# A change to a kernel

A Trainium2 kernel in raw Bass. Each change is traced through the code before it is run; then its result is given, and at the end why.

## The inputs

The reference program's inputs, by name, type and shape:

~~~text
x: float32 [32, 64, 256]
ctx_2048: float32 [32, 64, 256]
mask_BxS2_bk0: bool [32, 64]
g_xattn: float32 [2]
g_ffn: float32 [2]
L0_xattn_Wh: float32 [2, 128, 128]
L0_xattn_wg_w: float32 [256, 256]
L0_xattn_wo_w: float32 [256, 256]
L0_xattn_gn_gamma: float32 [256]
L0_xattn_gn_beta: float32 [256]
L0_ffn_gate_w: float32 [32, 256]
L0_ffn_bias_corr: float32 [32]
L0_ffn_up_w: float32 [32, 128, 256]
L0_ffn_down_w: float32 [32, 256, 128]
L0_ffn_shared_up_w: float32 [512, 256]
L0_ffn_shared_down_w: float32 [256, 512]
L1_ffn_w_gate: float32 [1024, 256]
L1_ffn_w_up: float32 [1024, 256]
L1_ffn_w_down: float32 [256, 1024]
L1_ffn_ln_weight: float32 [1024]
~~~

## The kernel

This version passes the check below. Parts that the changes do not touch are left out, as marked.

~~~python
from contextlib import ExitStack
import concourse.bass as bass
import numpy as np
from concourse import mybir
F32 = mybir.dt.float32
F16 = mybir.dt.float16
BF16 = mybir.dt.bfloat16
U32 = mybir.dt.uint32
I32 = mybir.dt.int32
U8 = mybir.dt.uint8
ALU = mybir.AluOpType
ACT = mybir.ActivationFunctionType
AX = mybir.AxisListType
P = 128
B, S, D = 32, 64, 256
T = B * S
NT = T // P
NP = NT // 2
K = D // P
H, HD = 2, 128
E, G, TOPG, TOPK, CAP = 32, 8, 4, 4, 128
HS = 512
NHS = HS // P
I = 1024
NI = I // P
# ... lines 26 to 31 stand in the diff
RA, RA_MASK = 25, 22
RA_STARTS = (0, 1, 2, 6, 7, 9, 11, 12, 13, 14, 15, 17, 19, 20, 21, 23, 24)
RB = 17
RB_STARTS = (0, 2, 4, 6)
class Item:
    def __init__(self, c, j=None):
        self.c, self.j, self.slot = c, j, c % 2
    def at(self, per=1, plus=0):
        if self.j is None:
            return self.c * per + plus
        assert self.c * per + plus >= 0
        return self.j * (2 * per) + (self.c * per + plus)
    def below(self, n):
        return self.j is None and self.c < n
def run_steps(eng, n, stages):
    top = max(lag for lag, _ in stages)
    first = top + 2
    turns = 0
    def step(t):
        for lag, stage in stages:
# ... lines 52 to 62 left out
def slot_free(done, i, per=1):
    return [] if i.below(2) else [(done, i.at(per, -per))]
def free(done, i, per=1, plus=0):
    return [] if i.below(1) else [(done, i.at(per, plus))]
# ... lines 67 to 70 left out
def build(nc, a, out):
    with ExitStack() as ctx:
        def sb(name, shape, dt=F32):
            return ctx.enter_context(nc.sbuf_tensor(name, shape, dt))
        def sem(name):
            return ctx.enter_context(nc.semaphore(name))
        psum = ctx.enter_context(nc.psum_tensor("psum", [P, 8, 512], F32))
        xn_dram = nc.dram_tensor("xn_dram", (T, D), F32, kind="Internal").ap()
        ye_dram = nc.dram_tensor("ye_dram", (E * CAP, D), F32, kind="Internal").ap()
        ident = sb("ident", [P, P])
# ... lines 81 to 87 left out
        sel = sb("sel", [2, P], BF16)
        mhalf = sb("mhalf", [P, 4])
        mround = sb("mround", [P, 1])
# ... lines 91 to 109 left out
        wdown = sb("wdown", [P, 1])
# ... lines 111 to 114 left out
        ctx_all = sb("ctx_all", [P, NT, D])
        ctxT_all = sb("ctxT_all", [P, K, T])
# ... lines 117 to 119 left out
        gath = big[:, 0, :].rearrange("p (s r d) -> p s r d", s=2, r=8)
        wraw = big[:, :, :].rearrange("p a n -> p (a n)")[:, 2 * NT * D - 3 * K * I:].rearrange("p (w n) -> p w n", w=3)
        bn = sb("bn", [P, 2, 2, 6])
        mv = sb("mv", [P, 2, 2, 2])
        ve = sb("ve", [P, 2, 2])
        rs = sb("rs", [P, 2, 2])
        sh = sb("sh", [P, 2, 2])
        bnx = sb("bnx", [P, 2, 2, 6])
        mvx = sb("mvx", [P, 2, 2, 2])
        vex = sb("vex", [P, 2, 2])
        rsx = sb("rsx", [P, 2, 2])
        shx = sb("shx", [P, 2, 2])
        xn = sb("xn", [P, 2, 2, D])
        xnT = sb("xnT", [P, 2, K, 2 * P])
        zr = sb("zr", [P, 2, 2, D])
        tr = sb("tr", [P, 2, K, 2 * P])
# ... lines 136 to 168 left out
        wk_all = sb("wk_all", [P, NT, TOPK])
        dst_all = sb("dst_all", [P, NT, TOPK], I32)
# ... lines 171 to 173 left out
        h2T = tr
        yr = rh[:, :, 0:2 * D].rearrange("p s (t d) -> p s t d", t=2)
# ... lines 176 to 178 left out
        psumr = sb("psumr", [P, 2, 2])
        prec = sb("prec", [P, 2, 2])
# ... lines 181 to 207 stand in the diff
        c_ctx = sem("ctx_in")
        c_w2 = sem("phase2_weights_in")
        c_w3 = sem("expert_weights_in")
        c_w4 = sem("ffn_weights_in")
# ... lines 212 to 219 stand in the diff
        gram_ps, gram_sb = sem("gram_ps"), sem("gram_sb")
        st1, rs1, xh1 = sem("stats1"), sem("rstd1"), sem("normed1")
# ... lines 222 to 225 left out
        am, at, bd = sem("a_matrix"), sem("a_transposed"), sem("a_blocks")
# ... lines 227 to 235 left out
        t3 = [sem(f"xe_transposed{e}") for e in range(2)]
        xeT3, u3, hr3 = sem("xeT_copied"), sem("h_ready"), sem("h_relu")
# ... lines 238 to 250 stand in the diff
        wait_values = {e.engine: [e.alloc_register(f"wait_value{n}") for n in range(4)]
                       for e in (nc.scalar, nc.vector, nc.gpsimd)}
        def hold(eng, *waits):
            waits = [(s, v) for s, v in waits if not isinstance(v, int) or v > 0]
            if eng.engine in wait_values and any(not isinstance(v, int) for _, v in waits):
                regs = iter(wait_values[eng.engine])
                values = []
                for _, v in waits:
                    if not isinstance(v, int):
                        reg = next(regs)
                        eng.reg_mov(reg, v)
                        v = reg
                    values.append(v)
                eng.wait_ge(half_ok, 1)
                waits = [(s, v) for (s, _), v in zip(waits, values)]
            for s, v in waits:
                eng.wait_ge(s, v)
# ... lines 268 to 271 left out
        def xt(i, t):
            return x_all[:, bass.ds(i.at(2, t), 1), :].rearrange("p a d -> p (a d)")
        def bank(b, *shape):
            v = psum[:, b, :]
            if len(shape) == 2:
                return v.rearrange("p (a b) -> p a b", a=shape[0])
            return v
        block = ctx.enter_context(nc.Block())
        @block.sync
        def _(sp):
            for name, t in (("whT", whT), ("wh", wh)):
                sp.dma_start(t[:, :, :], a[name]).then_inc(c_in, 16)
            sp.dma_start(ident[:, :], a["c_ident"]).then_inc(c_in, 16)
            sp.dma_start(dn[:, :, :], a["c_dn"]).then_inc(c_in, 16)
# ... lines 286 to 288 left out
            for i in range(2):
                sp.dma_start(x_all[:, tiles(Item(i)), :], xv[:, tiles(Item(i)), :]).then_inc(c_x[i], 16)
            with sp.Fori(0, (NP - 2) // 2) as j:
                for k in range(2):
                    i = Item(2 + k, j)
                    hold(sp, (c_x[k], i.at(8, -8 * k)))
                    sp.dma_start(x_all[:, tiles(i), :], xv[:, tiles(i), :]).then_inc(c_x[k], 16)
            sp.wait_ge(v1, NP // 2)
            for name, t in (("wg", wg), ("wo", wo), ("gateT", gateT), ("shup", shup), ("shdn", shdn), ("gnp", gnp)):
                sp.dma_start(t[:, :, :], a[name]).then_inc(c_w2, 16)
            for name, t in (("c_tri", tri), ("c_iota_c", iota_c), ("c_iota_e", iota_e), ("c_tokid", tokid)):
                sp.dma_start(t[:, :], a[name]).then_inc(c_w2, 16)
            sp.dma_start(biasc[:, :], a["bias"].to_broadcast([P, E])).then_inc(c_w2, 16)
            sp.wait_ge(v1, NP)
            sp.dma_start(upT[:, :, :, :], a["upT"]).then_inc(c_w3, 16)
            sp.dma_start(dnT[:, :, :], a["dnT"]).then_inc(c_w3, 16)
            sp.dma_start(ctx_all[:, :, :], cv).then_inc(c_ctx, 16)
            sp.dma_start(ctxT_all[:, :, :], ctv).then_inc(c_ctx, 16)
            xnv = xn_dram.rearrange("(n p) d -> p n d", p=P)
            def store_xn(i, s):
                hold(sp, (xn2, i.at(2, 2)))
                sp.dma_start(xnv[:, tiles(i), :], xn[:, s, :, :]).then_inc(xnst[s], 16)
            run_steps(sp, NP - 1, [(0, store_xn)])
            sp.wait_ge(o2, NP)
            sp.wait_ge(w2, NP)
            for n, name in enumerate(("w_gate", "w_up", "w_down")):
                sp.dma_start(wraw[:, n, :], a[name]).then_inc(c_w4, 16)
            store_xn(Item(NP - 1), (NP - 1) % 2)
            yev = ye_dram.rearrange("(e c) d -> c e d", c=CAP)
            def store_ye(i, s):
                hold(sp, (yc3, i.at(1, 1)))
                sp.dma_start(yev[:, tiles(i), :], yr[:, s, :, :]).then_inc(yst[s], 16)
            run_steps(sp, NG, [(0, store_ye)])
            sp.wait_ge(yc3, NG)
# ... lines 323 to 329 stand in the diff
                sp.wait_ge(ost[s], 16 * NP // 2)
        @block.gpsimd
        def _(pl):
            pl.memset(mhalf[:, :], -0.5).then_inc(half_ok, 1)
            pl.dma_start(gates[:, :], a["gates"].to_broadcast([P, 4])).then_inc(gates_in, 16)
            pl.dma_start(msk[:, :, :], a["mask"]).then_inc(mask_in, 16)
            pl.memset(ones[:, :], 1.0)
# ... lines 337 to 342 stand in the diff
            pl.memset(sel[:, :], 1.0).then_inc(half_ok, 1)
            pl.wait_ge(half_ok, 2)
            pl.affine_select(out=sel[:, :], in_=sel[:, :], compare_op=ALU.is_ge, fill=0.0, base=0,
                             pattern=[[1, P]], channel_multiplier=-S).then_inc(half_ok, 1)
            pl.wait_ge(half_ok, 3)
            pl.affine_select(out=sel[:, :], in_=sel[:, :], compare_op=ALU.is_ge, fill=0.0, base=S - 1,
                             pattern=[[-1, P]], channel_multiplier=S).then_inc(half_ok, 1)
            def rstd_shift(stats, val, mvb, veb, rsb, sh, eps, done):
                def stage(i, s):
                    hold(pl, (stats, val(i)))
                    pl.tensor_scalar(veb[:, s, :], mvb[:, s, :, 1], eps, None, ALU.add).then_inc(done, 1)
                    pl.tensor_scalar(sh[:, s, :], mvb[:, s, :, 0], -1.0, None, ALU.mult).then_inc(done, 1)
                    hold(pl, (done, i.at(4, 1)))
                    pl.tensor_tensor(rsb[:, s, :], veb[:, s, :], mhalf[:, 0:2], ALU.pow).then_inc(done, 1)
                    hold(pl, (done, i.at(4, 3)))
                    pl.tensor_tensor(sh[:, s, :], sh[:, s, :], rsb[:, s, :], ALU.mult).then_inc(done, 1)
                return stage
            def rstd(stats, val, mvb, veb, rsb, eps, done):
                def stage(i, s):
                    hold(pl, (stats, val(i)))
                    pl.tensor_scalar(veb[:, s, :], mvb[:, s, :, 1], eps, None, ALU.add).then_inc(done, 1)
                    hold(pl, (done, i.at(2, 1)))
                    pl.tensor_tensor(rsb[:, s, :], veb[:, s, :], mhalf[:, 0:2], ALU.pow).then_inc(done, 1)
                return stage
            run_steps(pl, NP, [(0, rstd(st1, lambda i: i.at(4, 4), mv, ve, rs, LN_EPS, rs1))])
            def route_weights(i, s):
                hold(pl, (ra, i.at(RA, RA)), *free(rb, i, RB))
                pl.tensor_scalar(wden[:, :, :], wden[:, :, :], 1e-20, None, ALU.add).then_inc(wns, 1)
                hold(pl, (wns, i.at(4, 1)))
                pl.tensor_tensor(wrec[:, :, 0], wden[:, :, 0], mone[:, :], ALU.pow).then_inc(wns, 1)
# ... lines 373 to 376 left out
                pl.tensor_scalar(wn[:, :, :], wn[:, :, :], tg[:, 2:3], ROUTE_SCALE, ALU.mult, ALU.mult).then_inc(wns, 1)
# ... lines 378 to 381 left out
            pl.wait_ge(su2, NP)
# ... lines 383 to 389 left out
            for s in range(2):
                pl.wait_ge(xnst[s], 16 * NP // 2)
            def gather_tokens(e):
                def stage(i, s):
                    hold(pl, (tixs[e], i.at(1, 1)), *slot_free(t3[e], i))
                    pl.indirect_dma_start(out=xe[:, s, e, :], out_offset=None, in_=xn_dram[:, :],
                                          in_offset=bass.IndirectOffsetOnAxis(ap=tix[:, s, e:e + 1], axis=0),
                                          bounds_check=T - 1, oob_is_err=False).then_inc(xg[2 * s + e], 16)
                return stage
            run_steps(pl, NG, [(1, gather_tokens(1)), (0, gather_tokens(0))])
# ... lines 400 to 429 stand in the diff
                return act.activation(dst_ap, src, func, **kw).then_inc(done, 1)
            ring = a["ctxT"].rearrange("(k p) t -> p k t", p=P)
            def load_ring(i, s):
                hold(act, *slot_free(s1, i))
# ... lines 434 to 451 left out
            def normalise(rsem, src, s, rsb, sh, done, dest, i, *waits):
                hold(act, (rsem, i.at(4, 4)), *waits)
                for t in range(2):
                    act.activation(dest[:, s, t, :], src(t), ACT.Identity, scale=rsb[:, s, t:t + 1],
                                   bias=sh[:, s, t:t + 1]).then_inc(done, 1)
# ... lines 457 to 461 left out
            def affine(i, s):
                hold(act, (zt2, i.at(1, 1)), *slot_free(wy2, i))
                for k in range(K):
                    ins = act.activation(tr[:, s, k, :], bank(2, K, 2 * P)[:, k, :], ACT.Identity,
                                         scale=gnp[:, 0, k:k + 1], bias=gnp[:, 1, k:k + 1])
# ... lines 467 to 482 left out
            def token_index(e):
                def stage(i, s):
                    hold(act, *slot_free(t3[e], i))
                    act.activation(tix[:, s, e:e + 1], idxf[:, bass.ds(i.at(2, e), 1)], ACT.Copy).then_inc(tixs[e], 1)
                return stage
            def copy_xeT(i, s):
                hold(act, (t3[0], i.at(1, 1)), (t3[1], i.at(1, 1)), *slot_free(u3, i))
                copy_to(xeT[:, s, :, :], bank(2, K, 2 * P), xeT3)
            def square_h(i, s):
                hold(act, (ht3, i.at(1, 1)), *slot_free(yd3, i))
                copy_to(h2T[:, s, 0, :], bank(4)[:, 0:2 * P], h23, ACT.Square)
            act.wait_ge(c_w4, 48)
            for n in range(3):
                act.activation(q_w[:, n, :], wraw[:, n, :], ACT.Abs, accum_out=wabs[:, n:n + 1]).then_inc(wq_a, 1)
# ... lines 497 to 545 stand in the diff
                return pe.matmul(o, l, r, start=first, stop=last, skip_group_check=True)
            pe.wait_ge(half_ok, 4)
            pe.wait_ge(c_in, 16 * 4)
            for h in range(H):
                ins = mm_(bank(0)[:, h * HD:(h + 1) * HD], whT[:, h, :], whT[:, h, :])
# ... lines 551 to 613 left out
            def p2_xt(i, s):
                last = i.j is None and i.c == NP - 1
# ... lines 616 to 635 left out
            def p2_sd(i, s):
                last = i.j is None and i.c == NP - 1
# ... lines 638 to 644 left out
            def p2_pos(i, s):
# ... lines 646 to 651 left out
                mm_(pos[:, E:2 * E], ones[:, :], mcum[:, :], False, True).then_inc(pos2, 1)
# ... lines 653 to 660 left out
            pe.wait_ge(vc1, NP)
# ... lines 662 to 665 left out
                def stage(i, s):
                    hold(pe, (xg[2 * s + e], landed(i, s)), *free(xeT3, i))
                    for k in range(K):
                        ins = pe.transpose(bank(2, K, 2 * P)[:, k, e * P:(e + 1) * P],
                                           xe[:, s, e, k * P:(k + 1) * P], ident[:, :])
                    ins.then_inc(t3[e], 1)
# ... lines 672 to 685 left out
            def p3_d(i, s):
                hold(pe, (h23, i.at(1, 1)), *slot_free(yc3, i))
                for e in range(2):
                    w = dnT[:, bass.ds(i.at(2, e), 1), :]
                    ins = mm_(bank(s, 2, D)[:, e, :], h2T[:, s, 0, e * P:(e + 1) * P],
                              w.rearrange("p a d -> p (a d)"))
                ins.then_inc(yd3, 1)
            pe.wait_ge(wq_a, 3)
            mm_(bank(6)[:, 0:3], onesf[:, :], wabs[:, 0:3]).then_inc(wq_s, 1)
# ... lines 695 to 773 stand in the diff
                def __init__(self, s_, i, per, n=0):
                    self.s, self.i, self.per, self.n = s_, i, per, n
                def __call__(self, ins):
                    self.n += 1
                    return ins.then_inc(self.s, 1)
                def sync(self, but=0):
                    hold(dve, (self.s, self.i.at(self.per, self.n - but)))
                def end(self):
                    assert self.n == self.per, (self.n, self.per)
            def stats(c, src, s, bnb, mvb):
                for t in range(2):
                    c(dve.bn_stats(bnb[:, s, t, :], src(t)))
                for t in range(2):
                    c.sync(1 - t)
                    c(dve.bn_aggr(mvb[:, s, t, :], bnb[:, s, t, :]))
# ... lines 789 to 795 left out
            def normalise(rsem, src, s, i, mvb, rsb, done, dest, *waits):
                hold(dve, (rsem, i.at(2, 2)), *waits)
                for t in range(2):
                    dve.tensor_scalar(dest[:, s, t, :], src(t), mvb[:, s, t, 0:1], rsb[:, s, t:t + 1],
                                      ALU.subtract, ALU.mult).then_inc(done, 1)
            def xtile(i):
                return lambda t: xt(i, t)
# ... lines 803 to 808 left out
            dve.wait_ge(s1, NP)
            dve.tensor_tensor(amat[:, :, 0:S], bank(3)[0:S, 0:H * S].rearrange("p (h t) -> p h t", h=H),
                              dn[:, :, :], ALU.mult).then_inc(am, 1)
            dve.wait_ge(am, 1)
            dve.scalar_tensor_tensor(amat[:, :, S:2 * S], amat[:, :, 0:S], -1.0, amat[:, :, 0:S],
                                     ALU.mult, ALU.max).then_inc(am, 1)
# ... lines 815 to 829 left out
            def wy(i, s):
                hold(dve, (aff, i.at(1, 1)), (w2, i.at(1, 1)), *slot_free(y2, i))
                dve.scalar_tensor_tensor(wyT[:, s, :, :], bank(3, K, 2 * P), 0.0, tr[:, s, :, :],
                                         ALU.max, ALU.mult).then_inc(wy2, 1)
# ... lines 834 to 841 left out
            def shared(i, s):
                hold(dve, (sd2, i.at(1, 1)))
                dve.scalar_tensor_tensor(x_all[:, tiles(i), :], bank(4, 2, D), tg[:, 2:3], x_all[:, tiles(i), :],
                                         ALU.mult, ALU.add).then_inc(sa2, 1)
# ... lines 846 to 933 left out
            def add_slots(i, s):
                hold(dve, (ix2, i.at(1, 1)), *free(ia2, i))
                dve.tensor_tensor(idxf[:, :], bank(1)[:, 2 * E:3 * E], idxf[:, :], ALU.add).then_inc(ia2, 1)
# ... lines 937 to 944 left out
            def relu_h(i, s):
                hold(dve, (u3, i.at(1, 1)), *slot_free(ht3, i))
                dve.tensor_scalar(hr[:, s, 0, :], bank(3)[:, 0:2 * P], 0.0, None, ALU.max).then_inc(hr3, 1)
            def copy_y(i, s):
# ... lines 949 to 954 stand in the diff
            dve.reciprocal(winv[:, :], wmean[:, :]).then_inc(wq_r, 1)
            dve.tensor_scalar(wdown[:, :], wmean[:, 2:3], 1.0 / 127.0, tg[:, 3:4], ALU.mult, ALU.mult).then_inc(wq_r, 1)
            dve.wait_ge(wq_r, 3)
            def ternary(i, s):
                n = K * I // NG
                cols = bass.ds(i.at(n), n)
                v = wraw[:, :, cols]
                c = Chain(wqs, i, 3)
                c(dve.tensor_tensor(v, v, winv[:, :, None].to_broadcast([P, 3, n]), ALU.mult))
                c.sync()
                c(dve.tensor_scalar(v, v, ROUND, ROUND + 1.0, ALU.add, ALU.min))
                c.sync()
# ... lines 967 to 988 stand in the diff
                   .then_inc(mx4, 1)
                hold(dve, (mx4, i.at(2, 1)))
                dve.tensor_scalar(nmx[:, s, :], smx[:, s, :], -SM_SCALE, None, ALU.mult).then_inc(mx4, 1)
            def x3(i, s):
                hold(dve, (ex4, i.at(1, 1)))
                c = Chain(x34, i, 8)
                c(dve.reciprocal(prec[:, s, :], psumr[:, s, :]))
                c.sync()
                c(dve.scalar_tensor_tensor(prt[:, s, :], smx[:, s, :], NEG / 2, prec[:, s, :], ALU.is_gt, ALU.mult))
                c.sync()
                hold(dve, (ro4, i.at(1, 1)))
                for t in range(2):
                    c(dve.scalar_tensor_tensor(xt(i, t), bank(6, 2, D)[:, t, :], prt[:, s, t:t + 1], xt(i, t),
                                               ALU.mult, ALU.add))
# ... lines 1003 to 1019 stand in the diff
                c(dve.reciprocal(qs[:, s, :], qc[:, s, :]))
                c(dve.tensor_tensor(cgu[:, s, :, :], qc[:, s, None, :].to_broadcast([P, 2, 2]),
                                    wmean[:, 0:2, None].to_broadcast([P, 2, 2]), ALU.mult))
                c.end()
# ... lines 1024 to 1072 stand in the diff
    expo = idx[None, :] - idx[:, None]
    d = np.where(expo[None] <= 0, gam[:, None, None] ** np.minimum(expo, 0)[None], np.float32(0)).astype(np.float32)
    d = d / np.sqrt(d.sum(axis=-1))[:, None, :]
# ... lines 1076 to 1083 left out
    def blocks(w, rows=P):
# ... lines 1085 to 1123 left out
~~~

## The check

Each version is built for the chip and then run in the instruction-level simulator with its race detector on. The run must end, and the outputs must be finite and agree with the reference within bounds. A version can fail by a data race, a semaphore race, a deadlock, NaN or inf, wrong values, a read of memory that it has not written, or a refusal by the build. The simulator fills memory that was never written with NaN and refuses most reads of bytes that still belong to an earlier tile.

## Change 1, to the kernel above

~~~diff
--- before.py
+++ after.py
@@ -26,6 +26,7 @@
 NG = E // 2
 ROUTE_SCALE = 2.5
 GN_EPS, LN_EPS, RMS_EPS, Q_EPS = 1e-3, 1e-5, 1e-6, 1e-5
+ROUND16 = 1536.0
 ROUND = 1.5 * 2.0 ** 23
 NEG = -1.6e31
 SM_SCALE = 1.0 / 16.0
@@ -181,27 +182,29 @@
         prt = sb("prt", [P, 2, 2])
         pT = rh[:, 1, 0:4 * P].rearrange("p (s m) -> p s m", s=2)
         x3n = zr
+        ident16 = sb("ident16", [P, P], F16)
+        q_up, q_down = sb("q_up", [P, 1]), sb("q_down", [P, 1])
         amx = sb("amx", [P, 2, 2])
         qc = sb("qc", [P, 2, 2])
         qs = sb("qs", [P, 2, 2])
         cgu = sb("cgu", [P, 2, 2, 2])
-        xq = tr
+        xq = tr[:, 0, :, :].bitcast(F16).rearrange("p k (s t d) -> p (k s) t d", s=1, t=2)
         xqT = rh[:, 0, 4 * P:8 * P].bitcast(BF16).rearrange("p (s k t) -> p s k t", s=2, k=K)
         upf = upT[:, :, :, :].rearrange("p e k h -> p (e k h)")
-        sg = upf[:, 0:2048].rearrange("p (s i) -> p s i", s=2)
-        hh = upf[:, 2048:4096].rearrange("p (s i) -> p s i", s=2)
-        hw = upf[:, 4096:6144].rearrange("p (s i) -> p s i", s=2)
+        sg = upf[:, 0:2048].rearrange("p (t i) -> p t i", t=2)
+        hh = upf[:, 2048:6144].rearrange("p (s t i) -> p s t i", s=2, t=2)
         sqj = upf[:, 6144:7168]
         lnw = upf[:, 7168:8192]
         dnf = dnT[:, :, :].rearrange("p e d -> p (e d)")
-        hq = dnf[:, 2048:4096].rearrange("p (s i) -> p s i", s=2)
-        hqT = dnf[:, 0:1024].bitcast(BF16).rearrange("p (s i) -> p s i", s=2)
+        hw = dnf[:, 2048:6144].rearrange("p (s t i) -> p s t i", s=2, t=2)
+        hq = dnf[:, 6144:7168].bitcast(F16).rearrange("p (t i) -> p t i", t=2)
+        hqT = dnf[:, 0:1024].bitcast(BF16).rearrange("p (t i) -> p t i", t=2)
         mnegb = shup[0:2, :, :].rearrange("p k n -> p (k n)").bitcast(BF16).rearrange("p (n a m) -> p n a m", n=NT, a=2)
-        sst = sb("sst", [P, 2, 1])
-        msq = sb("msq", [P, 2, 1])
-        rq = sb("rq", [P, 2, 1])
-        ham = sb("ham", [P, 2, 1])
-        hs1 = sb("hs1", [P, 2, 4])
+        sst = sb("sst", [P, 2, 2])
+        msq = sb("msq", [P, 2, 2])
+        rq = sb("rq", [P, 2, 2])
+        ham = sb("ham", [P, 2, 2])
+        hs1 = sb("hs1", [P, 2, 5, 2])
         c_in = sem("consts_in")
         c_x = [sem(f"x_in{i}") for i in range(2)]
         c_cr = [sem(f"ctxT_ring_in{i}") for i in range(2)]
@@ -212,8 +215,7 @@
         c_lnw = sem("ln_weight_in")
         tixs = [sem(f"token_index{e}") for e in range(2)]
         wns, wqs = sem("route_weight_steps"), sem("ternary_steps")
-        hss = [sem(f"h_rstd_steps{t}") for t in range(2)]
-        hsd = [sem(f"h_scale_steps{t}") for t in range(2)]
+        hss, hsd, id16 = sem("h_rstd_steps"), sem("h_scale_steps"), sem("ident16_ready")
         xsc, tbl = sem("x_scale_steps"), sem("table_loads")
         half_ok = sem("half_ok")
         gates_in, tg_ok = sem("gates_in"), sem("tanh_of_gates")
@@ -238,13 +240,17 @@
         ht3, h23, yd3, yc3 = sem("h_transposed"), sem("h_squared"), sem("ye_ready"), sem("ye_copied")
         yst = [sem(f"ye_stored{i}") for i in range(2)]
         gin = [[sem(f"rows_gathered{i}_{r}") for r in range(2)] for i in range(2)]
-        c4, rs4, xn4 = sem("combined"), sem("x2_rstd"), sem("x2_normed")
+        c4 = [sem(f"combined{t}") for t in range(2)]
+        rs4, xn4 = sem("x2_rstd"), sem("x2_normed")
         t4, xT4, sc4, mx4, ex4 = sem("x2_transposed"), sem("x2T_copied"), sem("scores4"), sem("scores_max"), sem("exp_done")
         pt4, pc4, ro4, x34 = sem("p_transposed"), sem("pT_copied"), sem("read_out"), sem("x3_stats")
-        rs5, qa5, q5, t5, qT5 = sem("x3_rstd"), sem("x3_absmax"), sem("x3_quant"), sem("xq_transposed"), sem("xqT_copied")
-        ga, gu, sl, hd, ssd = sem("gate_ready"), sem("up_ready"), sem("silu_done"), sem("h_done"), sem("h_sumsq")
-        hwd, hqd = sem("hw_done"), sem("h_quant")
-        ht, hc, dwn, fo = sem("hq_transposed"), sem("hqT_copied"), sem("down_ready"), sem("x4_ready")
+        xn5, rs5, qa5, q5, t5, qT5 = sem("x3_normed"), sem("x3_rstd"), sem("x3_absmax"), sem("x3_quant"), sem("xq_transposed"), sem("xqT_copied")
+        ga, gu = [sem(f"gate_ready{t}") for t in range(2)], [sem(f"up_ready{t}") for t in range(2)]
+        sl, hd = [sem(f"silu_done{t}") for t in range(2)], [sem(f"h_done{t}") for t in range(2)]
+        ssd, hwd = [sem(f"h_sumsq{t}") for t in range(2)], [sem(f"hw_done{t}") for t in range(2)]
+        hqd, dwn = [sem(f"h_quant{t}") for t in range(2)], [sem(f"down_ready{t}") for t in range(2)]
+        ht, hc = sem("hq_transposed"), sem("hqT_copied")
+        fo = [sem(f"x4_ready{t}") for t in range(2)]
         wq_a, wq_s, wq_r, wq_g = sem("w_abs"), sem("w_total"), sem("w_scale"), sem("w_quant")
         mask_in, mk = sem("mask_in"), sem("mask_ready")
         ost = [sem(f"out_stored{i}") for i in range(2)]
@@ -323,7 +329,7 @@
             sp.dma_start(lnw, a["lnw"].to_broadcast([P, I])).then_inc(c_lnw, 16)
             ov = out.rearrange("(n p) d -> p n d", p=P)
             def store_out(i, s):
-                hold(sp, (fo, i.at(2, 2)))
+                hold(sp, (fo[0], i.c + 1), (fo[1], i.c + 1))
                 sp.dma_start(ov[:, tiles(i), :], x_all[:, tiles(i), :]).then_inc(ost[s], 16)
             run_steps(sp, NP, [(0, store_out)])
             for s in range(2):
@@ -337,6 +343,8 @@
             pl.memset(onesf[:, :], 1.0)
             pl.memset(mround[:, :], -ROUND)
             pl.memset(mone[:, :], -1.0)
+            pl.memset(q_up[:, :], ROUND16)
+            pl.memset(q_down[:, :], -ROUND16)
             pl.memset(mcum[:, :], 0.0)
             pl.memset(idxf[:, :], 0.0)
             pl.memset(bda[:, :, :], 0.0)
@@ -400,30 +408,28 @@
             pl.wait_ge(wqs, 3 * NG)
             for s in range(2):
                 pl.wait_ge(yst[s], 16 * NG // 2)
-            def rows(part):
-                def stage(i, s):
-                    if part == 0:
-                        hold(pl, *slot_free(c4, i, 12))
-                    for r in range(2 * part, 2 * part + 2):
+            def rows(t, part):
+                def stage(i, s):
+                    hold(pl, (c4[t], 6 * (i.c - 2) + 4))
+                    for k in range(2 * part, 2 * part + 2):
                         pl.indirect_dma_start(
-                            out=gath[:, s, r, :], out_offset=None, in_=ye_dram[:, :],
-                            in_offset=bass.IndirectOffsetOnAxis(
-                                ap=dst_all[:, 2 * i.c + r // TOPK, r % TOPK:r % TOPK + 1], axis=0),
-                            bounds_check=E * CAP - 1, oob_is_err=False).then_inc(gin[s][r // TOPK], 16)
-                return stage
-            def h_rstd(t):
-                def stage(i, s):
-                    hold(pl, (ssd, i.at(2, t + 1)), *free(hqd, i, 2, t - 1))
-                    pl.tensor_scalar(msq[:, t, :], sst[:, t, :], 1.0 / I, RMS_EPS, ALU.mult, ALU.add)\
-                      .then_inc(hss[t], 1)
-                    hold(pl, (hss[t], i.at(2, 1)))
-                    pl.tensor_tensor(rq[:, t, :], msq[:, t, :], mhalf[:, 0:1], ALU.pow).then_inc(hss[t], 1)
-                return stage
+                            out=gath[:, s, t * TOPK + k, :], out_offset=None, in_=ye_dram[:, :],
+                            in_offset=bass.IndirectOffsetOnAxis(ap=dst_all[:, 2 * i.c + t, k:k + 1], axis=0),
+                            bounds_check=E * CAP - 1, oob_is_err=False).then_inc(gin[s][t], 16)
+                return stage
+            def x2_rstd(i, s):
+                hold(pl, (c4[0], 6 * (i.c + 1)), (c4[1], 6 * (i.c + 1)))
+                rstd_shift(c4[1], lambda i: 6 * (i.c + 1), mv, ve, rs, sh, LN_EPS, rs4)(i, s)
+            def h_rstd(i, s):
+                n = i.c
+                hold(pl, (ssd[0], n + 1), (ssd[1], n + 1), (hsd, 5 * (n - 1)))
+                pl.tensor_scalar(msq[:, s, :], sst[:, s, :], 1.0 / I, RMS_EPS, ALU.mult, ALU.add).then_inc(hss, 1)
+                hold(pl, (hss, 2 * n + 1))
+                pl.tensor_tensor(rq[:, s, :], msq[:, s, :], mhalf[:, 0:2], ALU.pow).then_inc(hss, 1)
             pl.wait_ge(rb, RB * NP)
             run_steps(pl, NP, [
-                (0, rows(0)), (1, rstd_shift(c4, lambda i: i.at(12, 12), mv, ve, rs, sh, LN_EPS, rs4)),
-                (0, rows(1)), (0, rows(3)), (0, rows(2)), (3, h_rstd(1)), (2, h_rstd(0)),
-                (1, rstd(x34, lambda i: i.at(8, 8), mvx, vex, rsx, LN_EPS, rs5))])
+                (5, h_rstd), (3, rstd(x34, lambda i: i.at(8, 8), mvx, vex, rsx, LN_EPS, rs5)), (1, rows(1, 0)),
+                (1, rows(1, 1)), (0, rows(0, 0)), (0, rows(0, 1)), (1, x2_rstd)])
         @block.scalar
         def _(act):
             def copy_to(dst_ap, src, done, func=ACT.Copy, **kw):
@@ -497,49 +503,54 @@
             act.wait_ge(ia2, NP)
             run_steps(act, NG, [(0, token_index(0)), (4, square_h), (2, copy_xeT), (0, token_index(1))])
             def x2n(i, s):
-                normalise(rs4, lambda t: xt(i, t), s, rs, sh, xn4, xn, i, *slot_free(t4, i))
+                normalise(rs4, lambda t: xt(i, t), s, rs, sh, xn4, xn, i, (t4, i.c - 1))
             def copy_x2T(i, s):
-                hold(act, (t4, i.at(1, 1)), *slot_free(sc4, i))
+                hold(act, (t4, i.c + 1), (sc4, i.c - 1))
                 copy_to(xnT[:, s, :, :], bank(4, K, 2 * P), xT4)
             def exps(i, s):
-                hold(act, (mx4, i.at(2, 2)), *slot_free(pt4, i))
+                hold(act, (mx4, 2 * (i.c + 1)), (pt4, i.c - 1))
                 for t in range(2):
                     ins = act.activation(pexp[:, s, t, :], bank(5)[:, t * P:(t + 1) * P], ACT.Exp, scale=SM_SCALE,
                                          bias=nmx[:, s, t:t + 1], accum_out=psumr[:, s, t:t + 1])
                 ins.then_inc(ex4, 1)
             def copy_pT(i, s):
-                hold(act, (pt4, i.at(1, 1)), *slot_free(ro4, i))
+                hold(act, (pt4, i.c + 1), (ro4, i.c - 1))
                 copy_to(pT[:, s, :], bank(4)[:, 0:2 * P], pc4, ACT.Identity, scale=tg[:, 1:2])
             def copy_xqT(i, s):
-                hold(act, (t5, i.at(1, 1)), *slot_free(gu, i, 2))
-                copy_to(xqT[:, s, :, :], bank(4, K, 2 * P), qT5, ACT.Identity, bias=mround[:, :])
+                hold(act, (t5, i.c + 1), (gu[1], i.c - 1), (ga[1], i.c - 1))
+                copy_to(xqT[:, s, :, :], bank(4, K, 2 * P), qT5, ACT.Identity, bias=q_down[:, :])
             def silu(t):
                 def stage(i, s):
-                    hold(act, (ga, i.at(2, t + 1)), *free(hd, i, 2, t - 1))
+                    hold(act, (ga[t], i.c + 1), (hd[t], i.c))
                     act.activation(sg[:, t, :].rearrange("p (b n) -> p b n", b=2), psum[:, 0:2, :], ACT.Silu,
-                                   scale=cgu[:, s, 0, t:t + 1]).then_inc(sl, 1)
+                                   scale=cgu[:, s, 0, t:t + 1]).then_inc(sl[t], 1)
                 return stage
             def sumsq(t):
                 def stage(i, s):
-                    hold(act, (hd, i.at(2, t + 1)), *([] if i.below(1) and t == 0 else [(ssd, i.at(2, t))]),
-                         *free(hss[t], i, 2, -1))
-                    act.activation(sqj, hh[:, t, :], ACT.Square, accum_out=sst[:, t, :]).then_inc(ssd, 1)
-                return stage
-            def copy_hqT(t, b):
-                def stage(i, s):
-                    hold(act, (ht, i.at(4, 2 * t + b + 1)), *free(dwn, i, 2, t - 1))
-                    copy_to(hqT[:, t, b * 512:(b + 1) * 512], bank(7), hc, ACT.Identity, bias=mround[:, :])
+                    hold(act, (hd[t], i.c + 1), (ssd[1 - t], i.c + (0 if t == 0 else 1)), (hss, 2 * (i.c - 1)))
+                    act.activation(sqj, hh[:, s, t, :], ACT.Square, accum_out=sst[:, s, t:t + 1]).then_inc(ssd[t], 1)
+                return stage
+            def hquant(t):
+                def stage(i, s):
+                    hold(act, (hsd, 5 * (i.c + 1)), (hwd[t], 2 * (i.c + 1)), (ht, 4 * i.c - 2 + 2 * t))
+                    copy_to(hq[:, t, :], hw[:, s, t, :], hqd[t], ACT.Identity, scale=hs1[:, s, 3, t:t + 1],
+                            bias=q_up[:, :])
+                return stage
+            def copy_hqT(c):
+                t, b = divmod(c, 2)
+                def stage(i, s):
+                    hold(act, (ht, 4 * i.c + c + 1), (dwn[t], i.c))
+                    copy_to(hqT[:, t, b * 512:(b + 1) * 512], bank(7), hc, ACT.Identity, bias=q_down[:, :])
                 return stage
             def load_table(func, n):
                 def stage(i, s):
-                    if not (i.below(1) and n == 0):
-                        hold(act, (tbl, i.at(2, n)))
+                    hold(act, (tbl, 2 * i.c + n))
                     act.activation(table[:, :], mround[:, :], func).then_inc(tbl, 1)
                 return stage
             run_steps(act, NP, [
-                (3, copy_hqT(1, 0)), (3, copy_hqT(1, 1)), (1, copy_xqT), (0, x2n), (2, copy_hqT(0, 0)),
-                (0, copy_x2T), (1, silu(0)), (1, load_table(ACT.Exp, 0)), (0, exps), (2, sumsq(1)),
-                (2, copy_hqT(0, 1)), (0, copy_pT), (1, sumsq(0)), (1, load_table(ACT.Silu, 1)), (1, silu(1))])
+                (5, copy_hqT(2)), (3, silu(1)), (1, copy_x2T), (5, copy_hqT(3)), (4, hquant(0)), (4, hquant(1)),
+                (1, load_table(ACT.Exp, 0)), (1, exps), (2, copy_xqT), (4, copy_hqT(0)), (3, sumsq(0)), (1, copy_pT),
+                (4, copy_hqT(1)), (1, load_table(ACT.Silu, 1)), (2, silu(0)), (3, sumsq(1)), (0, x2n)])
         @block.tensor
         def _(pe):
             def mm_(o, l, r, first=True, last=True):
@@ -695,79 +706,75 @@
             pe.wait_ge(c_w3, 32)
             run_steps(pe, NG, [(0, p3_t(0)), (2, p3_ht), (0, p3_t(1)), (1, p3_u), (2, p3_d)])
             def x2t(i, s):
-                hold(pe, (xn4, i.at(2, 2)), *free(qT5, i))
+                hold(pe, (xn4, 2 * (i.c + 1)), (pc4, i.c))
                 for t in range(2):
                     for k in range(K):
                         ins = pe.transpose(bank(4, K, 2 * P)[:, k, t * P:(t + 1) * P],
                                            xn[:, s, t, k * P:(k + 1) * P], ident[:, :])
                 ins.then_inc(t4, 1)
             def score(i, s):
-                hold(pe, (xT4, i.at(1, 1)), *free(ex4, i))
+                hold(pe, (xT4, i.c + 1), (ex4, i.c))
                 for t in range(2):
                     o = bank(5)[:, t * P:(t + 1) * P]
-                    mm_(o, sel[:, :], mnegb[:, bass.ds(i.at(2, t), 1), :, :].rearrange("p n a m -> p (n a m)"),
+                    mm_(o, sel[:, :], mnegb[:, bass.ds(2 * i.c + t, 1), :, :].rearrange("p n a m -> p (n a m)"),
                         True, False)
                     for k in range(K):
                         ins = mm_(o, xnT[:, s, k, t * P:(t + 1) * P],
-                                  ctxT_all[:, k, bass.ds(i.at(2 * P, t * P), P)], False, k == K - 1)
+                                  ctxT_all[:, k, bass.ds(2 * i.c * P + t * P, P)], False, k == K - 1)
                 ins.then_inc(sc4, 1)
             def pt(i, s):
-                hold(pe, (ex4, i.at(1, 1)), (xT4, i.at(1, 1)))
+                hold(pe, (ex4, i.c + 1), (xT4, i.c + 1), (qT5, i.c))
                 for t in range(2):
                     ins = pe.transpose(bank(4)[:, t * P:(t + 1) * P], pexp[:, s, t, :], ident[:, :])
                 ins.then_inc(pt4, 1)
             def read(i, s):
-                hold(pe, (pc4, i.at(1, 1)), *free(x34, i, 8, -4))
+                hold(pe, (pc4, i.c + 1), (x34, 8 * i.c - 4))
                 for t in range(2):
                     ins = mm_(bank(6, 2, D)[:, t, :], pT[:, s, t * P:(t + 1) * P],
-                              ctx_all[:, bass.ds(i.at(2, t), 1), :].rearrange("p a d -> p (a d)"))
+                              ctx_all[:, bass.ds(2 * i.c + t, 1), :].rearrange("p a d -> p (a d)"))
                 ins.then_inc(ro4, 1)
             def xqt(i, s):
-                hold(pe, (q5, i.at(2, 2)), (pc4, i.at(1, 1)))
+                hold(pe, (q5, 2 * (i.c + 1)), (xT4, min(i.c + 2, NP)), (pc4, i.c + 1))
                 for t in range(2):
                     for k in range(K):
-                        ins = pe.transpose(bank(4, K, 2 * P)[:, k, t * P:(t + 1) * P],
-                                           xq[:, s, t, k * P:(k + 1) * P], ident[:, :])
+                        ins = mm_(bank(4, K, 2 * P)[:, k, t * P:(t + 1) * P],
+                                  xq[:, s, t, k * P:(k + 1) * P], ident16[:, :])
                 ins.then_inc(t5, 1)
-            def project(w, t):
-                def stage(i, s):
-                    if w == 0:
-                        hold(pe, (qT5, i.at(1, 1)), *([] if i.below(1) and t == 0 else [(sl, i.at(2, t))]),
-                             *(free(fo, i, 2, -1) if t else slot_free(fo, i, 2)))
-                    else:
-                        hold(pe, (qT5, i.at(1, 1)), *([] if i.below(1) and t == 0 else [(hd, i.at(2, t))]))
+            def project(w, t, *before):
+                def stage(i, s):
+                    hold(pe, (qT5, i.c + 1), *[(b[0], min(i.c + b[1], NP)) for b in before])
                     for b in range(2):
                         for k in range(K):
                             ins = mm_(psum[:, 2 * w + b, :], xqT[:, s, k, t * P:(t + 1) * P],
                                       q_w[:, w, k * I + b * 512:k * I + (b + 1) * 512], k == 0, k == K - 1)
-                    ins.then_inc(gu if w else ga, 1)
-                return stage
-            def hqt(t, b):
-                def stage(i, s):
-                    first = i.below(1) and t == 0 and b == 0
-                    hold(pe, (hqd, i.at(2, t + 1)), *([] if first else [(hc, i.at(4, 2 * t + b))]))
-                    for c in range(4):
-                        ins = pe.transpose(bank(7)[:, c * P:(c + 1) * P],
-                                           hq[:, t, (4 * b + c) * P:(4 * b + c + 1) * P], ident[:, :])
+                    ins.then_inc((gu if w else ga)[t], 1)
+                return stage
+            def hqt(c):
+                t, b = divmod(c, 2)
+                def stage(i, s):
+                    hold(pe, (hqd[t], i.c + 1), (hc, 4 * i.c + c))
+                    for n in range(4):
+                        ins = mm_(bank(7)[:, n * P:(n + 1) * P],
+                                  hq[:, t, (4 * b + n) * P:(4 * b + n + 1) * P], ident16[:, :])
                     ins.then_inc(ht, 1)
                 return stage
-            def down(t):
-                def stage(i, s):
-                    last = i.j is None and i.c == NP - 1
-                    hold(pe, (hc, i.at(4, 2 * t + 2)), (sl, i.at(2, 2 if last else 3 + t)),
-                         *free(fo, i, 2, t - 1))
+            def down(t, *before):
+                def stage(i, s):
+                    hold(pe, (hc, 4 * i.c + 2 * t + 2), *[(b[0], min(i.c + b[1], NP)) for b in before])
                     for c in range(NI):
                         ins = mm_(bank(t)[:, 0:D], hqT[:, t, c * P:(c + 1) * P],
                                   q_w[:, 2, c * D:(c + 1) * D], c == 0, c == NI - 1)
-                    ins.then_inc(dwn, 1)
+                    ins.then_inc(dwn[t], 1)
                 return stage
             pe.wait_ge(c_ctx, 32)
             pe.wait_ge(mk, 2)
             pe.wait_ge(wqs, 3 * NG)
+            pe.wait_ge(id16, 1)
             run_steps(pe, NP, [
-                (3, hqt(1, 1)), (3, down(1)), (1, xqt), (2, hqt(0, 0)), (1, project(0, 0)), (0, x2t),
-                (0, score), (1, project(1, 0)), (2, hqt(0, 1)), (1, project(1, 1)), (0, pt), (2, down(0)),
-                (0, read), (1, project(0, 1)), (2, hqt(1, 0))])
+                (4, hqt(1)), (2, project(0, 0, (sl[1], 0), (fo[0], -2), (fo[1], -2))), (1, read), (4, hqt(2)),
+                (2, project(1, 0, (hd[1], 0))), (2, project(0, 1, (sl[0], 1))), (0, x2t), (4, hqt(3)),
+                (4, down(0, (sl[1], 3))), (0, score), (4, down(1, (sl[1], 3))), (3, hqt(0)), (1, xqt),
+                (2, project(1, 1, (hd[0], 1))), (0, pt)])
         @block.vector
         def _(dve):
             class Chain:
@@ -949,6 +956,7 @@
                 st = landed_before(yst[s], i, s)
                 hold(dve, (yd3, i.at(1, 1)), *st)
                 dve.tensor_copy(yr[:, s, :, :], bank(s, 2, D)).then_inc(yc3, 1)
+            dve.tensor_copy(ident16[:, :], ident[:, :]).then_inc(id16, 1)
             dve.wait_ge(wq_s, 1)
             dve.tensor_scalar(wmean[:, :], bank(6)[:, 0:3], 1.0 / (I * D), Q_EPS, ALU.mult, ALU.max).then_inc(wq_r, 1)
             dve.wait_ge(wq_r, 1)
@@ -967,22 +975,22 @@
                 c(dve.tensor_scalar(q_w[:, :, cols], v, ROUND - 1.0, ROUND, ALU.max, ALU.subtract))
                 c.end()
             run_steps(dve, NG, [(1, ternary), (3, copy_y), (1, relu_h)])
-            def combine(i, s):
-                c = Chain(c4, i, 12)
-                if not i.below(1):
-                    hold(dve, *[(gin[s][t], i.at(8 * TOPK, 16 * TOPK - 8 * TOPK * s)) for t in range(2)])
-                order = [(k, t) for k in range(TOPK) for t in range(2)]
-                for k, t in sorted(order, key=lambda kt: kt[1]) if i.below(1) else order:
-                    if i.below(1) and k == 0:
-                        dve.wait_ge(gin[s][t], 16 * TOPK)
-                    if k > 0:
-                        c.sync(0 if i.below(1) else 1)
-                    w = wk_all[:, bass.ds(i.at(2, t), 1), k:k + 1].rearrange("p a b -> p (a b)")
-                    c(dve.scalar_tensor_tensor(xt(i, t), gath[:, s, t * TOPK + k, :], w, xt(i, t),
-                                               ALU.mult, ALU.add))
-                c.sync()
-                stats(c, xtile(i), s, bn, mv)
-                c.end()
+            def combine(t):
+                def stage(i, s):
+                    c = Chain(c4[t], i, 6)
+                    hold(dve, (gin[s][t], 16 * TOPK * (i.c // 2 + 1)))
+                    for k in range(TOPK):
+                        if k > 0:
+                            c.sync()
+                        w = wk_all[:, bass.ds(2 * i.c + t, 1), k:k + 1].rearrange("p a b -> p (a b)")
+                        c(dve.scalar_tensor_tensor(xt(i, t), gath[:, s, t * TOPK + k, :], w, xt(i, t),
+                                                   ALU.mult, ALU.add))
+                    c.sync()
+                    c(dve.bn_stats(bn[:, s, t, :], xt(i, t)))
+                    c.sync()
+                    c(dve.bn_aggr(mv[:, s, t, :], bn[:, s, t, :]))
+                    c.end()
+                return stage
             def smax(i, s):
                 hold(dve, (sc4, i.at(1, 1)), *slot_free(x34, i, 8))
                 dve.tensor_reduce(smx[:, s, :], bank(5)[:, 0:2 * P].rearrange("p (t m) -> p t m", t=2), AX.X, ALU.max)\
@@ -1003,17 +1011,17 @@
                 c.sync()
                 stats(c, xtile(i), s, bnx, mvx)
                 c.end()
+            def x3_norm(i, s):
+                hold(dve, (rs5, 2 * (i.c + 1)), (x34, 8 * (i.c + 1)))
+                for t in range(2):
+                    dve.tensor_scalar(x3n[:, s, t, :], xt(i, t), mvx[:, s, t, 0:1], rsx[:, s, t:t + 1],
+                                      ALU.subtract, ALU.mult).then_inc(xn5, 1)
             def x3_absmax(i, s):
-                hold(dve, (rs5, i.at(2, 2)), (x34, i.at(8, 8)))
-                c = Chain(qa5, i, 3)
-                for t in range(2):
-                    c(dve.tensor_scalar(x3n[:, s, t, :], xt(i, t), mvx[:, s, t, 0:1], rsx[:, s, t:t + 1],
-                                        ALU.subtract, ALU.mult))
-                c.sync()
-                c(dve.tensor_reduce(amx[:, s, :], x3n[:, s, :, :], AX.X, ALU.max, apply_absolute_value=True))
-                c.end()
+                hold(dve, (xn5, 2 * (i.c + 1)))
+                dve.tensor_reduce(amx[:, s, :], x3n[:, s, :, :], AX.X, ALU.max, apply_absolute_value=True)\
+                   .then_inc(qa5, 1)
             def x_scale(i, s):
-                hold(dve, (qa5, i.at(3, 3)))
+                hold(dve, (qa5, i.c + 1))
                 c = Chain(xsc, i, 3)
                 c(dve.tensor_scalar(qc[:, s, :], amx[:, s, :], Q_EPS, 1.0 / 127.0, ALU.max, ALU.mult))
                 c.sync()
@@ -1024,49 +1032,47 @@
             def x3_quant(i, s):
                 hold(dve, (xsc, i.at(3, 3)), *slot_free(t5, i))
                 for t in range(2):
-                    dve.tensor_scalar(xq[:, s, t, :], x3n[:, s, t, :], qs[:, s, t:t + 1], ROUND, ALU.mult, ALU.add)\
+                    dve.tensor_scalar(xq[:, s, t, :], x3n[:, s, t, :], qs[:, s, t:t + 1], ROUND16, ALU.mult, ALU.add)\
                        .then_inc(q5, 1)
             def h_(t):
                 def stage(i, s):
-                    hold(dve, (gu, i.at(2, t + 1)), (sl, i.at(2, t + 1)), *free(ssd, i, 2, t - 1))
-                    dve.scalar_tensor_tensor(hh[:, t, :].rearrange("p (b n) -> p b n", b=2), psum[:, 2:4, :],
+                    hold(dve, (gu[t], i.c + 1), (sl[t], i.c + 1), (ssd[t], i.c - 1))
+                    dve.scalar_tensor_tensor(hh[:, s, t, :].rearrange("p (b n) -> p b n", b=2), psum[:, 2:4, :],
                                              cgu[:, s, 1, t:t + 1], sg[:, t, :].rearrange("p (b n) -> p b n", b=2),
-                                             ALU.mult, ALU.mult).then_inc(hd, 1)
+                                             ALU.mult, ALU.mult).then_inc(hd[t], 1)
                 return stage
             def hw_(t):
                 def stage(i, s):
-                    hold(dve, (hd, i.at(2, t + 1)))
-                    dve.tensor_tensor(hw[:, t, :], hh[:, t, :], lnw[:, :], ALU.mult).then_inc(hwd, 1)
-                    hold(dve, (hwd, i.at(4, 2 * t + 1)))
-                    dve.tensor_reduce(ham[:, t, :], hw[:, t, :], AX.X, ALU.max, apply_absolute_value=True)\
-                       .then_inc(hwd, 1)
-                return stage
-            def hquant(t):
-                def stage(i, s):
-                    hold(dve, (hss[t], i.at(2, 2)), (hwd, i.at(4, 2 * t + 2)))
-                    c = Chain(hsd[t], i, 4)
-                    c(dve.tensor_scalar(hs1[:, t, 0:1], ham[:, t, :], rq[:, t, :], Q_EPS, ALU.mult, ALU.max))
-                    c.sync()
-                    c(dve.reciprocal(hs1[:, t, 1:2], hs1[:, t, 0:1]))
-                    c(dve.tensor_tensor(hs1[:, t, 3:4], hs1[:, t, 0:1], wdown[:, :], ALU.mult))
-                    c.sync(1)
-                    c(dve.tensor_scalar(hs1[:, t, 2:3], hs1[:, t, 1:2], rq[:, t, :], 127.0, ALU.mult, ALU.mult))
-                    c.sync()
-                    c.end()
-                    hold(dve, *free(ht, i, 4, 2 * t - 2))
-                    dve.tensor_scalar(hq[:, t, :], hw[:, t, :], hs1[:, t, 2:3], ROUND, ALU.mult, ALU.add)\
-                       .then_inc(hqd, 1)
-                return stage
+                    hold(dve, (hd[t], i.c + 1), (hqd[t], i.c - 1))
+                    dve.tensor_tensor(hw[:, s, t, :], hh[:, s, t, :], lnw[:, :], ALU.mult).then_inc(hwd[t], 1)
+                    hold(dve, (hwd[t], 2 * i.c + 1))
+                    dve.tensor_reduce(ham[:, s, t:t + 1], hw[:, s, t, :], AX.X, ALU.max, apply_absolute_value=True)\
+                       .then_inc(hwd[t], 1)
+                return stage
+            def hscale(i, s):
+                hold(dve, (hss, 2 * (i.c + 1)), (hwd[0], 2 * (i.c + 1)), (hwd[1], 2 * (i.c + 1)),
+                     (hqd[0], i.c - 1), (hqd[1], i.c - 1))
+                c = Chain(hsd, i, 5)
+                c(dve.tensor_tensor(hs1[:, s, 0, :], ham[:, s, :], rq[:, s, :], ALU.mult))
+                c.sync()
+                c(dve.tensor_scalar(hs1[:, s, 1, :], hs1[:, s, 0, :], Q_EPS, None, ALU.max))
+                c(dve.tensor_scalar(hs1[:, s, 4, :], hs1[:, s, 0, :], Q_EPS, wdown[:, :], ALU.max, ALU.mult))
+                c.sync(1)
+                c(dve.reciprocal(hs1[:, s, 2, :], hs1[:, s, 1, :]))
+                c.sync()
+                c(dve.scalar_tensor_tensor(hs1[:, s, 3, :], hs1[:, s, 2, :], 127.0, rq[:, s, :], ALU.mult, ALU.mult))
+                c.end()
             def final(t):
                 def stage(i, s):
-                    hold(dve, (dwn, i.at(2, t + 1)))
-                    dve.scalar_tensor_tensor(xt(i, t), bank(t)[:, 0:D], hs1[:, t, 3:4], xt(i, t),
-                                             ALU.mult, ALU.add).then_inc(fo, 1)
+                    hold(dve, (dwn[t], i.c + 1), (hsd, 5 * (i.c + 1)))
+                    dve.scalar_tensor_tensor(xt(i, t), bank(t)[:, 0:D], hs1[:, s, 4, t:t + 1], xt(i, t),
+                                             ALU.mult, ALU.add).then_inc(fo[t], 1)
                 return stage
             dve.wait_ge(c_lnw, 16)
             run_steps(dve, NP, [
-                (1, x3), (2, hquant(0)), (1, x3_absmax), (3, final(1)), (1, x_scale), (0, combine), (1, x3_quant),
-                (2, h_(1)), (2, hw_(1)), (0, smax), (1, h_(0)), (1, hw_(0)), (2, final(0)), (2, hquant(1))])
+                (4, hw_(1)), (2, x3), (3, h_(0)), (4, hscale), (0, combine(0)), (2, x3_norm), (2, x3_absmax),
+                (2, x_scale), (1, smax), (2, x3_quant), (3, hw_(0)), (5, final(0)), (5, final(1)), (3, h_(1)),
+                (0, combine(1))])
 def decay_masks():
     gam = (1.0 - 2.0 ** (-5.0 - np.arange(H, dtype=np.float32))).astype(np.float32)
     idx = np.arange(S, dtype=np.float32)
~~~

### Trace

1. Hunks in order:
 - Constants: `ROUND16 = 1536.0`.
 - Buffers: `ident16`, `q_up`, `q_down` are new. `xq` is an F16 view of `tr[:,0]`. `hh` and `hw` gain slots, `hq` becomes F16, `hs1` is `[P,2,5,2]`, and `sst/msq/rq/ham` are widened.
 - Semaphores: `c4, ga, gu, sl, hd, ssd, hwd, hqd, dwn, fo` are split per t. `hss/hsd` are merged, and `xn5` and `id16` are new.
 - SP: `store_out` waits on both `fo`.
 - Pool: two memsets, `rows(t, part)`, `x2_rstd`, `h_rstd` on both tiles, new lags.
 - ACT: `hquant` moves here, `copy_hqT(c)`, new order.
 - PE: `xqt`/`hqt` become fp16 matmuls, new waits, new order (banks 0-7).
 - DVE: `ident16` copy, `combine(t)`, `x3_norm` split off, `hscale`, new order.

2. Do bare `i.c` values break a rolled loop? `run_steps` is partly left out, but prints `turns = 0`. The old `rows` already indexed `dst_all[:, 2 * i.c + ...]` with a plain integer. Both point to full unrolling, where `i.at(n, m)` equals `n*c+m`. NP = 8.

3. View shapes.
 - `tr[:,0]` is 512 fp32 per partition, or 1024 fp16, viewed as [2,2,256]: exact.
 - `upf` and `dnf` hold 8192 words each. `sg` 0-2048, `hh` 2048-6144 (2·2·1024), `sqj` 6144-7168, `lnw` 7168-8192 are disjoint.
 - `hqT` 0-1024, `hw` 2048-6144, `hq` 6144-7168 (2048 fp16) are disjoint.
 - `h2T` shares `tr` with `xq`, but the last `copy_y` waits `yd3`, so `p3_d` is finished before `x3_quant(0)`. Added space is a few hundred bytes.

4. Arithmetic. |q| ≤ 127, so q+1536 lies in 1409..1663, where fp16 spacing is 1. The fp32 result therefore rounds to an integer when written as F16. `mm_` with `ident16` gives `xq.T @ I` in fp32 PSUM, exactly, and `q_down` removes 1536 before the bf16 write. Both matmul operands are 16-bit. Each start flag clears bits only, and nothing accumulates in these blocks, so earlier data stays, as the Trainium skill's PSUM page says of `first_mm`.

5. `hscale`: op 1 ham·rq; sync; op 2 max; op 3 max·wdown; `sync(1)` waits count 2, covering op 2; op 4 reciprocal; sync; op 5 127·rq. That is five counts for `Chain(hsd, i, 5)`. Row 3 is the quantising scale and row 4 the output scale, which `final` reads. Correct.

6. Who writes the new constants first? `q_up`/`q_down` are Pool memsets issued before the last three `half_ok` steps. ACT reaches them only after later Pool work (`rs4`). `ident16` is written by DVE and PE has `pe.wait_ge(id16, 1)`. `ident` itself arrived before PE and DVE did phase 1.

7. Gathers. `rows(t,·)` for item n waits `c4[t] >= 6(n-2)+4`, the four reads of item n-2. n=0,1: none. n=7: 34. `gin[s][t]` gains 64 per item, and combine waits 64·(n//2+1). n=7: 256, the full total. The next item on that semaphore is gated behind the combine, so increments of two items cannot mix.

8. Does `x2_rstd(n)` overwrite `rs/sh` while `x2n(n-2)` reads them? It waits for `combine(1)(n)`. DVE step n has `smax(n-1)` before that, needing `sc4 = n`, hence `x2t(n-1)`, hence `x2n(n-1)`. ACT is FIFO per the Trainium skill, so `x2n(n-2)` has ended. Closed.

9. Bank 4 on PE: `x2t(n)`, `xqt(n-1)`, `pt(n)`. `x2t(n)` waits `pc4 = n` (reader of `pt(n-1)`). `xqt(n-1)` waits `xT4 = n+1`. `pt(n)` waits `qT5 = n`, the copy of `xqt(n-1)`. Last: `xqt(7)` waits `xT4 = min(9,8)` and `pc4 = 8`, covering `pt(7)`. Closed.

10. Banks 0/1 in PE step n: `project(0,0)(n-2)` waits `fo[0], fo[1] = n-4`, both finals of n-5, whose downs ran in step n-1. `project(0,1)` waits `sl[0] = n-1`. `down(·)(n-4)` waits `sl[1] = n-1`, i.e. `silu(1)(n-2)`. At item 7 the clamp gives 8. Banks 2/3: `project(1,0)` waits `hd[1] = n-2`, `project(1,1)` waits `hd[0] = n-1`. Bank 5 waits `ex4`. Bank 6 waits `x34 = 8c-4`, after both reads of `x3(c-1)`. Bank 7: hqt order is 1,2,3 of n-4, then 0 of n-3, and copies run 2,3,0,1, matching `hc = 4c+c'`. No collision.

11. SBUF reuse.
 - `hh[s,t]` waits `ssd[t] = c-1`; `sg[t]` waits `hd[t] = c`; `hw[s,t]` waits `hqd[t] = c-1`.
 - `hq[t]` waits `ht = 4c-2+2t`, both blocks of the previous item; `hqT[t]` waits `dwn[t] = c`.
 - `sst` waits `hss = 2(c-1)`, `rq` waits `hsd = 5(c-1)`.
 - `hs1` row 3 waits `hqd = c-1`. Row 4 is read by `final(c-2)` in DVE step c+3, before `hscale(c)` in step c+4.
 - `cgu[s]`: `x_scale(c)` is in DVE step c+2, `h_(1)(c-2)` ended step c+1 after `sl[1] = c-1`.
 - `xqT` waits `gu[1]` and `ga[1] = c-1`; `xnT`, `pT`, `pexp`, `xn` wait their consumers two items back.

12. Is there a cycle? `x2t(n)` sits mid PE step n but needs `x2n(n)`, last in ACT step n. That needs `x2_rstd(n)` in Pool step n+1 and `combine(1)(n)`, last in DVE step n.
 - Pool step n+1 first needs `ssd` of n-4 (ACT step n-1) and `x3(n-2)` (early DVE step n): available.
 - DVE step n needs: `ro4 = n-1`, `gu[0] = n-2` from PE step n-1; `hss` of n-4 as above; `sc4 = n`; `dwn` of n-5; `gu[1] = n-2`. Of these, all but `hss` are PE step n-1 work.
 - The tail of PE step n-1 needs `copy_x2T(n-1)`, `hqT3(n-5)`, `hquant(0)(n-4)`, `exps(n-1)`, `copy_xqT(n-2)` from ACT step n, in that issue order. `hquant` needs `hscale(n-4)`, which precedes `smax` on DVE.
 - ACT step n needs from PE step n only `hqt(1)(n-4)` and `project(0,0)(n-2)`, both before `x2t(n)`. Its late `sumsq(1)(n-3)` needs `h_(1)(n-3)`, which needs `project(1,1)(n-3)` of PE step n-1.
 No wait points forward.

13. Ends. Trip 0: negative or zero waits are dropped by `hold`. Item 0 has `down(0)` waiting `sl[1] = 3`, produced by `silu(1)(2)` after `project(0,1)(2)` in PE step 4, before `down`. Final trips: clamps to 8 match the last increments. `xqt(6)` in step 7 waits `xT4 = 8`, from `copy_x2T(7)` in ACT step 8. Before it, `silu(1)(5)` needs `project(0,1)(5)` of PE step 7, already issued. `store_out` waits `fo[0], fo[1] = c+1`.

14. Weighing: no fault found. The riskiest new access is the `down` write into banks 0/1 that the gate projections of newer items also use. It is closed by `(sl[1], 3)` with the `min(..., NP)` clamp and by the `fo` waits in `project(0,0)`. What remains is the unseen part of `run_steps` and builder checks on the new views. The forecast is a pass.

Verdict before the run: it passes the check (chance of passing: 83 in 100).

### Result

The version failed with a data race.

~~~text
PsumBankConflict: PSUM bank conflict (core 0): PE WRITE(psum) and the earlier DVE READ(psum) both use PSUM bank 0, partitions 0-31, and nothing orders them: the earlier instruction is DVE instruction #921 and engine PE is only synchronized with DVE instructions through #920.
Prior Instruction I-5469 : DVE TensorScalarPtr wait:S[h_scale_steps]>=35 out=[dt.float32@x_all_set+3072:[[4096, 128], [1, 256]]] in=[dt.float32@psum_set:[[4096, 128], [1, 256]], dt.float32@hs1_set+8:[[20, 128], [1, 1]], dt.float32@x_all_set+3072:[[4096, 128], [1, 256]]] op0=AluOpType.mult reverse0=False op1=AluOpType.add reverse1=False apply_transpose=False is_tensor_scalar_addr=False is_scalar_tensor_tensor=True is_tensor_tensor_scan=False negate_second_output=False  update:S[x4_ready0]++1
Current Instruction I-3670 :  PE Matmult wait:S[silu_done1]>=8 out=[dt.float32@psum_set:[[4096, 128], [1, 256]]] in=[dt.bfloat16@q_w_set+4096:[[6144, 128], [1, 256]], dt.bfloat16@dnT_set:[[16384, 128], [1, 128]]] start_tensor_calc=True stop_tensor_calc=False tile_size=(128, 128) tile_position=(0, 0) 
~~~

## Trying a fix

The prior DVE instruction waits `h_scale_steps` 35 and raises `x4_ready0`: `final(0)` of item 6 (x_all offset 3072 is tile 12), reading bank 0. The PE line, waiting `silu_done1` 8, is `down(0)` of item 7. The change took the `fo` wait out of `down`, leaving it to `project(0,0)`. That lags 2 and `down` lags 4, so PE steps 10 and 11 have no gate projection; item 7's last asked only `fo` 5. Item 6 is still covered: `hqt(3)` needs `copy_hqT(2)`, behind `sumsq(1)` of item 7, hence behind the finals of item 5. Item 7 has no such chain; `hsd` 40 stops just before `final(0)` of item 6. `down(1)` in bank 1 has the same gap. Each `down(t)` must itself wait for `fo[t]` of the preceding item; a longer project wait cannot reach these steps.

~~~diff
--- before.py
+++ after.py
@@ -774,5 +774,5 @@
                 (4, hqt(1)), (2, project(0, 0, (sl[1], 0), (fo[0], -2), (fo[1], -2))), (1, read), (4, hqt(2)),
                 (2, project(1, 0, (hd[1], 0))), (2, project(0, 1, (sl[0], 1))), (0, x2t), (4, hqt(3)),
-                (4, down(0, (sl[1], 3))), (0, score), (4, down(1, (sl[1], 3))), (3, hqt(0)), (1, xqt),
+                (4, down(0, (sl[1], 3), (fo[0], 0))), (0, score), (4, down(1, (sl[1], 3), (fo[1], 0))), (3, hqt(0)), (1, xqt),
                 (2, project(1, 1, (hd[0], 1))), (0, pt)])
         @block.vector
~~~

Item c now waits `fo[t]` at c, so item 7 waits 7, after the final of item 6 on the same bank. In earlier steps `project(0,0)` already demanded that count; in step 10 `hqt(3)` implied it. The finals of item 6 need only its downs from PE step 10 and DVE work already needed by `hquant` of item 7, so no cycle appears. The remaining risk is another fault hidden behind this one. Chance of passing: 86 in 100.

The patched version passed the check.

The run confirms that the named pair is now ordered; it was not run on a chip. The patch cures the fault and gives up only the unsafe overlap of `down` with an unfinished final. The `down(1)` half was not tested alone. "must itself wait" is too strong: the same counts awaited earlier in PE's stream, as in `hqt(3)`, would also order both. The step orders assume the left-out body of `run_steps`.

## Why change 1 failed

The Trainium skill's PSUM page gives the rule: accesses by TensorE and VectorE to one bank and quadrant must be kept apart in time. Before the change, `down` itself carried that order in `*free(fo, i, 2, t - 1)`. A chip can be harmed: the page reports `PSUM_COLLISION` and wrong data, and an early matmul could also replace a result that the final has not yet read.

The trace in hindsight. Step 10 went wrong in its conclusion "No collision", and step 13 left the same question out at the ends. Step 10 asked of the downs only whether `silu` had read the gate projections in the banks and whether the wait can be met: "At item 7 the clamp gives 8". It never paired `down(t)(n)` with the previous reader of its bank, `final(t)(n-1)`. In step 13, "clamps to 8 match the last increments" is true, but it shows that the wait ends, not what it protects.

Step 14 named the right access, but credited the clamp and the `fo` waits in `project(0,0)`. Putting the last item into those lines shows that the count is too low. The diff also removes the old direct wait of `down`, and asking what replaced it exposes the gap.

At item 6 the `fo` chain is short as well, but there the order of the stages supplies another path. Such a path has to be traced for each of the last items, since it can hold for one and fail for the next.

To carry over. When a change drops a direct wait on the reader of a reused buffer, such as a PSUM bank, and relies on waits of later pipeline items, recompute that chain for the last items. A clamp such as `min(..., NP)` keeps the wait satisfiable but can lose the ordering that the missing items supplied.
